# A change to a kernel

A Trainium2 kernel in raw Bass. Each change is traced through the code before it is run; then its result is given, and at the end why.

## The inputs

From the reference program:

~~~python
kernel_name = 'mk_xattn_ffn_d2_seqx_r2_65d3b3'
~~~

The reference program's inputs, by name, type and shape:

~~~text
x: float32 [16, 100, 512]
ctx_1024: float32 [16, 722, 512]
mask_BxS2_bf0: bool [16, 722]
mask_BxS2_bk1: bool [16, 722]
L0_xattn_wq: float32 [512, 512]
L0_xattn_wk: float32 [512, 512]
L0_xattn_wv: float32 [512, 512]
L0_xattn_wo: float32 [512, 512]
L0_xattn_bo: float32 [512]
L0_ffn_norm_w: float32 [512]
L0_ffn_gate_w: float32 [8, 512]
L0_ffn_gate_b: float32 [8]
L0_ffn_mlp1_w: float32 [8, 1024, 512]
L0_ffn_mlp1_b: float32 [8, 1024]
L0_ffn_mlp2_w: float32 [8, 512, 512]
L0_ffn_mlp2_b: float32 [8, 512]
L1_xattn_U_w: float32 [512, 512]
L1_xattn_D_param: float32 [1, 512]
L1_ffn_wg: float32 [512, 8]
L1_ffn_W1: float32 [8, 512, 2048]
L1_ffn_b1: float32 [8, 2048]
L1_ffn_W2: float32 [8, 2048, 512]
L1_ffn_b2: float32 [8, 512]
~~~

## The kernel

This version passes the check below. Parts that the changes do not touch are left out, as marked.

~~~python
from contextlib import ExitStack
import numpy as np
import concourse.bass as bass
from concourse import mybir
F32 = mybir.dt.float32
F32R = mybir.dt.float32r
I32 = mybir.dt.int32
U8 = mybir.dt.uint8
ALU = mybir.AluOpType
ACT = mybir.ActivationFunctionType
AX = mybir.AxisListType
P = 128
BATCH, Q, D = 16, 100, 512
KEYS = 722
KH = KEYS // 2
KTILES = -(-KEYS // P)
KLAST = KEYS - (KTILES - 1) * P
DC = D // P
HEADS, HD = 16, 32
HPC = P // HD
TOKENS = BATCH * Q
GROUPS = 4
GT = TOKENS // GROUPS
BPG = BATCH // GROUPS
# ... lines 25 to 27 left out
BLK = 256
# ... lines 29 to 43 left out
        self.eng, self.sem, self.value = eng, sem, 0
# ... lines 45 to 48 left out
class Scope(ExitStack):
# ... lines 50 to 57 left out
    def sb(self, name, shape, dt=F32):
        return self.enter_context(self.nc.sbuf_tensor(f"{self.stage}_{name}", shape, dt))
    def ps(self, name, shape, dt=F32):
        return self.enter_context(self.nc.psum_tensor(f"{self.stage}_{name}", shape, dt))
    def sem(self, name):
        self.signals.append(self.nc.alloc_semaphore(f"{self.stage}_{name}"))
        return self.signals[-1]
    def sems(self, name, n):
        return [self.sem(f"{name}{i}") for i in range(n)]
def load_constants(nc, io, k):
    with Scope(nc, "const") as s:
# ... lines 69 to 71 left out
        with nc.Block() as block:
# ... lines 73 to 77 left out
            def _(pool):
# ... lines 79 to 83 left out
                step(pool.affine_select(out=k.before[:, :], in_=k.ones[:, :], compare_op=ALU.is_gt, fill=0.0,
# ... lines 85 to 130 left out
def high(act, dst, src, func=ACT.Copy):
    return act.activation(dst, src, func)
def low(eng, dst, src, upper):
    return eng.tensor_tensor(dst, src, upper.bitcast(F32), ALU.subtract)
# ... lines 135 to 137 left out
def norm_and_project(nc, io, k, name, weight, w_parts, out, steps, source=None, cleared=()):
    with Scope(nc, name) as s:
# ... lines 140 to 145 left out
        whole = s.sb("whole", [P, 2, GT])
# ... lines 147 to 149 left out
        w_loaded, w_h_ready, w_l_ready = s.sem("w_loaded"), s.sem("w_h_ready"), s.sem("w_l_ready")
# ... lines 151 to 155 left out
        proj_done, acc_free = s.sem("proj_done"), s.sem("acc_free")
        part_h_ready, part_l_ready = s.sem("part_h_ready"), s.sem("part_l_ready")
        out_stored = s.sem("out_stored")
        with nc.Block() as block:
            @block.sync
            def _(sp):
                for g in range(GROUPS):
                    at = slice(g * BPG, (g + 1) * BPG)
                    if source is not None:
                        sp.dma_start(k.x[:, at, :], source[:, at, :]).then_inc(x_loaded[g], 16)
# ... lines 166 to 170 left out
                for dst in cleared:
                    flat = dst.rearrange("(p r) d -> p (r d)", p=P)
                    for at in range(0, flat.shape[1], width):
                        sp.dma_start(flat[:, at:at + width], zeros[:, :]).then_inc(zeros_stored, 16)
# ... lines 175 to 184 left out
            def _(pool):
# ... lines 186 to 188 left out
                low(pool, w_parts[1][:, :, :], w[:, :, :], w_parts[0][:, :, :]).then_inc(w_l_ready, 1)
            @block.vector
            def _(dve):
                step = Chain(dve, own)
                dve.sem_inc(turned_free, 2)
                if source is not None:
# ... lines 195 to 206 left out
                def lower_rows(b, half):
                    dve.wait_ge(rows_h_ready, b + 1)
                    at = bass.ds(b * Q, Q)
                    low(dve, rows_l[:, :, at], turned[:, half, 0:DC * Q].rearrange("p (c q) -> p c q", c=DC),
                        rows_h[:, :, at]).then_inc(turned_free, 1)
# ... lines 212 to 215 left out
                dve.sem_inc(acc_free, DC)
                dve.sem_inc(part_l_ready, 2)
                def take(g, m):
                    dve.wait_ge(proj_done, g * DC + (m + 1))
                    dve.wait_ge(part_l_ready, g * DC + (m + 1))
                    steps(dve, whole[:, m % 2, :], acc[:, m, 0:GT], m).then_inc(acc_free, 1)
                def lower_out(g, m):
                    dve.wait_ge(part_h_ready, g * DC + (m + 1))
                    at = bass.ds(g * GT, GT)
                    low(dve, parts[1][:, m, at], whole[:, m % 2, :], parts[0][:, m, at]).then_inc(part_l_ready, 1)
# ... lines 226 to 242 left out
            def _(act):
                def upper_rows(b, half):
                    act.wait_ge(turn_done, b + 3)
                    high(act, rows_h[:, :, bass.ds(b * Q, Q)],
                         turned[:, half, 0:DC * Q].rearrange("p (c q) -> p c q", c=DC)).then_inc(rows_h_ready, 1)
                def group(g, more):
                    for m in range(DC):
# ... lines 250 to 252 left out
                        high(act, parts[0][:, m, bass.ds(g * GT, GT)], whole[:, m % 2, :]).then_inc(part_h_ready, 1)
                def upper_weights():
                    act.wait_ge(w_loaded, 16)
                    high(act, w_parts[0][:, :, :], w[:, :, :]).then_inc(w_h_ready, 1)
                if source is not None:
# ... lines 258 to 260 left out
                if source is None:
# ... lines 262 to 268 left out
            def _(pe):
                def turn(b, half):
                    pe.wait_ge(norm_done, b + 1)
                    pe.wait_ge(turned_free, b + 1)
                    for c in range(DC):
                        mm = pe.transpose(turned[:, half, c * Q:(c + 1) * Q],
                                          rows[:, half, c * P:(c + 1) * P], k.ident[0:Q, 0:Q])
                    mm.then_inc(turn_done, 1)
                def group(g, more):
                    pe.wait_ge(turned_free, 2 + BPG + g * BPG)
                    for m in range(DC):
                        if more:
                            turn((g + 1) * BPG + m, m % 2)
                        pe.wait_ge(acc_free, g * DC + (m + 1))
                        for c in range(DC):
                            cols, at = slice(m * P, (m + 1) * P), bass.ds(g * GT, GT)
                            mm = times(pe, acc[:, m, 0:GT], [part[:, c, cols] for part in w_parts],
                                       (rows_h[:, c, at], rows_l[:, c, at]), c == 0, c == DC - 1)
                        mm.then_inc(proj_done, 1)
                pe.sem_inc(turn_done, 2)
                for b in range(BPG):
                    turn(b, b % 2)
                pe.wait_ge(w_l_ready, 1)
                with pe.Fori(0, GROUPS - 1) as g:
                    group(g, True)
                group(GROUPS - 1, False)
def row(t, b):
    return t[:, bass.ds(b, 1), :].rearrange("p a d -> p (a d)")
def first_attention(nc, io, k):
    SIDES = ((0, KEYS // 2 + 1), (KEYS // 2 + 1, KEYS // 2 - 1))
    N = SIDES[0][1]
    TRIPLE = 3 * HD
    K_CHUNKS = 2 * DC
    CHUNKS = K_CHUNKS + KTILES
    FIRST = 2
    assert CHUNKS + FIRST <= HEADS
    PER = CHUNKS + 1
    PAIR = 2 * HPC
# ... lines 307 to 314 stand in the diff
        wo = s.sb("wo", [P, DC, D])
        bo = s.sb("bo", [Q, D])
# ... lines 317 to 322 stand in the diff
        neg_max = s.sb("neg_max", [Q, 2])
        total = s.sb("total", [Q, 2])
        inv_total = s.sb("inv_total", [Q, 2])
        probs = s.sb("probs", [Q, 2, KEYS])
        probs_t = s.sb("probs_t", [P, 2, KTILES, Q])
        out_t = s.sb("out_t", [P, DC, Q])
        x = s.sb("x", [Q, 2, D])
        scores = s.ps("scores", [P, 2, 2, D])
        turned = s.ps("turned", [P, 2, D])
        heads_out = s.ps("heads_out", [P, D])
        proj = s.ps("proj", [P, D])
        wk_loaded, wv_loaded, wo_loaded, w_h_ready, w_l_ready = (
# ... lines 335 to 340 stand in the diff
        turn_done, probs_t_ready, values_done = s.sem("turn_done"), s.sem("probs_t_ready"), s.sem("values_done")
        out_t_ready, prepared_psum = s.sem("out_t_ready"), s.sem("prepared_psum")
        x_loaded, x_stored = s.sems("x_loaded", 2), s.sems("x_stored", 2)
        summed = s.sem("summed")
        bo_added, x_added = s.sem("bo_added"), s.sem("x_added")
        PACKED = 16 * 3 * HPC
        def index(b, c):
            return CHUNKS + PER * b + c
        def k_index(c):
            return c if c < K_CHUNKS // 2 else c - KTILES
        def bank(n, c):
            return heads_out if n is None and c % 2 else proj
        def side_keys(side):
            return slice(SIDES[side][0], sum(SIDES[side]))
        def scores_of(h):
            return scores[0:Q, h % 2, :, :].rearrange("p s n -> p (s n)")[:, 2:2 * D]\
                .rearrange("p (s n) -> p s n", s=2)[:, :, 0:N - 1]
        with nc.Block() as block:
            @block.sync
            def _(sp):
                def load_ctx(b):
                    sp.dma_start(ctx_t[:, :, :], io["ctx_t"][bass.ds(b, 1)].rearrange("a p c n -> p (a c) n"))\
                      .then_inc(ctx_loaded, 16)
                def load_q(b, half):
                    for group, part in enumerate(PARTS[0]):
                        for j in range(HPC):
                            dst = q_pack[group * HD:(group + 1) * HD, half, :, :].bitcast(F32)\
                                .rearrange("p (m j) q -> p j m q", j=HPC)[:, j, :, :]
                            sp.dma_start(dst, io["q_parts"][part, j * HD:(j + 1) * HD, :, bass.ds(b * Q, Q)])\
                              .then_inc(q_loaded[half], 16)
                def pack(pair):
                    for j in range(HPC):
                        for group, part in enumerate(PARTS[1]):
                            dst = k_pack[group * HD:(group + 1) * HD, pair * PAIR:(pair + 1) * PAIR, :].bitcast(F32)\
                                .rearrange("p (m j) n -> p j m n", j=HPC)[:, j, :, :]
                            sp.dma_start(dst, keys[part][j * HD:(j + 1) * HD, :, :].bitcast(F32))\
                              .then_inc(packed[pair], 16)
                def load_x(b, half):
                    sp.dma_start(x[:, half, :], row(io["x"], b)).then_inc(x_loaded[half], 16)
                sp.dma_start(vals[:, 0, 0:DC, :], io["wk"]).then_inc(wk_loaded, 16)
                load_ctx(0)
                sp.dma_start(vals[:, 1, 0:DC, :], io["wv"]).then_inc(wv_loaded, 16)
                load_q(0, 0)
                load_q(1, 1)
                sp.dma_start(wo[:, :, :], io["wo"]).then_inc(wo_loaded, 16)
                sp.dma_start(bo[:, :], io["bo"].partition_broadcast(Q)).then_inc(wo_loaded, 16)
                load_x(0, 0)
                load_x(1, 1)
                sp.wait_ge(ctx_l_ready, 2)
                load_ctx(1)
# ... lines 391 to 397 stand in the diff
                        sp.wait_ge(ctx_l_ready, 2 * b + 4)
# ... lines 399 to 405 stand in the diff
                    sp.wait_ge(x_added, b + 1)
                    sp.dma_start(row(io["x1"], b), x[:, half, :]).then_inc(x_stored[half], 16)
                    if after:
                        sp.wait_ge(x_stored[half], 16 * i + 16)
                        load_x(b + 2, half)
                with sp.Fori(0, BATCH // 2 - 1) as i:
                    for half in range(2):
                        batch(2 * i + half, i, half, True, True)
                batch(BATCH - 2, BATCH // 2 - 1, 0, True, False)
                batch(BATCH - 1, BATCH // 2 - 1, 1, False, False)
                for half in range(2):
                    sp.wait_ge(x_stored[half], 16 * (BATCH // 2))
            @block.gpsimd
            def _(pool):
                def split_side(b, side):
                    pool.wait_ge(ctx_h_ready, 2 * b + (side + 1))
                    at = side_keys(side)
                    low(pool, ctx_l[:, :, at], ctx_t[:, :, at], ctx_h[:, :, at]).then_inc(ctx_l_ready, 1)
                def add_bo(i, half):
                    pool.wait_ge(x_loaded[half], 16 * i + 16)
                    pool.tensor_tensor(x[:, half, :], x[:, half, :], bo[:, :], ALU.add).then_inc(bo_added, 1)
                for side in range(2):
                    split_side(0, side)
                pool.wait_ge(wo_loaded, 32)
                add_bo(0, 0)
                for side in range(2):
                    split_side(1, side)
                add_bo(0, 1)
                with pool.Fori(0, BATCH // 2 - 1) as i:
                    for half in range(2):
                        for side in range(2):
                            split_side(2 * i + (half + 2), side)
                        add_bo(i + 1, half)
                pool.wait_ge(bo_added, BATCH)
            @block.tensor
            def _(pe):
                def make_chunk(n, c, half):
                    kind, m, side = order[c]
                    out = bank(n, c)
                    if n is not None:
                        pe.wait_ge(bank_free, index(n, c) + 1)
                    elif c:
                        pe.wait_ge(bank_free, c)
                    if kind == "k":
                        w = SIDES[side][1]
                        for d in range(DC):
                            mm = times(pe, out[:, 0:w], [part[:, d, m * P:(m + 1) * P] for part in wk],
                                       [part[:, d, side_keys(side)] for part in (ctx_h, ctx_l)], d == 0, d == DC - 1)
                    else:
                        w = P if m < KTILES - 1 else KLAST
# ... lines 456 to 458 left out
                    mm.then_inc(proj_done, 1)
                def make_scores(g, h, half):
                    pe.matmul(scores[0:Q, h % 2, 0, 2:2 + N], q_pack[:, half, h, :], k_pack[:, h, 0:N],
                              start=True, stop=True)
                    pe.matmul(scores[0:Q, h % 2, 1, 0:N], q_pack[:, half, h, :], k_pack[:, h, KEYS - N:KEYS],
                              start=True, stop=True).then_inc(scores_done, 1)
                def turn(g, h):
                    pe.wait_ge(probs_ready, g + 1)
                    pe.wait_ge(probs_t_ready, g + 1)
                    for t in range(KTILES):
                        n = P if t < KTILES - 1 else KLAST
# ... lines 470 to 472 left out
                def times_values(g, h, half):
                    pe.wait_ge(probs_t_ready, g + 2)
                    m, j = divmod(h, HPC)
                    for t in range(KTILES):
                        n = P if t < KTILES - 1 else KLAST
                        mm = pe.matmul(heads_out[HD * j:HD * (j + 1), m * Q:(m + 1) * Q],
                                       vals[0:n, half, t, h * HD:(h + 1) * HD], probs_t[0:n, h % 2, t, :],
                                       start=(t == 0), stop=(t == KTILES - 1), tile_position=(0, HD * j))
                    mm.then_inc(values_done, 1)
                def project_out(b, n):
                    pe.wait_ge(out_t_ready, b + 2)
                    pe.wait_ge(bank_free, n + 1)
                    for c in range(DC):
                        mm = pe.matmul(proj[0:Q, :], out_t[:, c, :], wo[:, c, :], start=(c == 0), stop=(c == DC - 1))
                    mm.then_inc(proj_done, 1)
                def step(b, i, h, half, more):
                    g = b * HEADS + h
                    if h <= HEADS - 2:
                        if h + 1 == PAIR:
                            pe.wait_ge(packed[1], PACKED * b + PACKED)
                        pe.wait_ge(exp_done, g)
                        make_scores(g + 1, h + 1, half)
                    elif more:
                        if h == HEADS - 1:
                            pe.wait_ge(packed[0], PACKED * b + 2 * PACKED)
                            pe.wait_ge(q_loaded[1 - half], (16 * 3 * HPC) * (i + half) + 16 * 3 * HPC)
                        pe.wait_ge(exp_done, g)
                        make_scores(g + 1, h + 1 - HEADS, 1 - half)
                    if more and FIRST <= h < FIRST + CHUNKS:
                        c = h - FIRST
# ... lines 503 to 505 left out
                def finish_step(b, h, half, more):
                    g = b * HEADS + h
                    if h < HEADS or more:
                        turn(g, h % HEADS)
# ... lines 510 to 512 left out
                def batch(b, i, half, more):
                    for h in range(FIRST, HEADS + 1):
                        step(b, i, h, half, more)
                        finish_step(b, h, half, more)
                    if more:
                        step(b + 1, None, 1, 1 - half, more)
                        project_out(b, index(b, CHUNKS))
                        finish_step(b + 1, 1, 1 - half, True)
                    else:
                        project_out(b, index(b, 0))
                pe.sem_inc(turn_done, 2)
                pe.sem_inc(values_done, 2)
                pe.wait_ge(prepared_psum, 1)
                pe.wait_ge(w_l_ready, 1)
                pe.wait_ge(ctx_l_ready, 1)
                for c in range(CHUNKS):
                    if c == 2:
                        pe.wait_ge(ctx_l_ready, 2)
                    if c == K_CHUNKS // 2:
                        pe.wait_ge(w_l_ready, 2)
                    make_chunk(None, c, 0)
                pe.wait_ge(packed[0], PACKED)
                pe.wait_ge(q_loaded[0], 16 * 3 * HPC)
                pe.wait_ge(wo_loaded, 32)
                make_scores(0, 0, 0)
                make_scores(1, 1, 0)
                turn(0, 0)
                pe.wait_ge(bank_free, 1 + CHUNKS)
                step(0, None, 1, 0, True)
                finish_step(0, 1, 0, True)
                with pe.Fori(0, BATCH // 2 - 1) as i:
                    for half in range(2):
                        batch(2 * i + half, i, half, True)
                batch(BATCH - 2, BATCH // 2 - 1, 0, True)
                batch(BATCH - 1, BATCH // 2 - 1, 1, False)
            @block.scalar
# ... lines 549 to 568 stand in the diff
                    act.activation(probs[:, h % 2, :].rearrange("p (s n) -> p s n", s=2), scores_of(h),
                                   ACT.Exp, bias=neg_max[:, h % 2:h % 2 + 1],
                                   accum_out=total[:, h % 2:h % 2 + 1]).then_inc(exp_done, 1)
                def copy_turned(g, h):
                    act.wait_ge(turn_done, g + 3)
                    act.wait_ge(values_done, g + 1)
                    act.activation(probs_t[:, h % 2, :, :].rearrange("p (s t) q -> p s (t q)", s=2),
                                   turned[:, :, 0:3 * Q], ACT.Copy).then_inc(probs_t_ready, 1)
                def split_side(b, side):
                    act.wait_ge(ctx_loaded, 16 * b + 16)
                    at = side_keys(side)
                    high(act, ctx_h[:, :, at], ctx_t[:, :, at]).then_inc(ctx_h_ready, 1)
                def step(b, h, half, more, after):
                    if h <= HEADS - 2 or more:
                        exponentials(b * HEADS + (h + 1), (h + 1) % HEADS)
                    if more and FIRST <= h < FIRST + CHUNKS:
                        take_chunk(b, h - FIRST, b * K_CHUNKS + K_CHUNKS, 1 - half)
                    if h < HEADS or more:
                        copy_turned(b * HEADS + h, h % HEADS)
                    if after and h - FIRST == side_free[0]:
                        act.wait_ge(proj_done, index(b, side_free[0]))
                        split_side(b + 2, 0)
                def batch(b, half, more, after):
                    for h in range(FIRST, HEADS + 1):
                        step(b, h, half, more, after)
                    if more:
                        step(b + 1, 1, 1 - half, True, False)
                    if after:
                        act.wait_ge(proj_done, index(b, side_free[1]))
                        split_side(b + 2, 1)
                act.wait_ge(wk_loaded, 16)
                high(act, wk[0][:, :, :], vals[:, 0, 0:DC, :]).then_inc(w_h_ready, 1)
                for side in range(2):
                    split_side(0, side)
                act.wait_ge(wv_loaded, 16)
# ... lines 604 to 614 stand in the diff
                    for half in range(2):
                        batch(2 * i + half, half, True, True)
                batch(BATCH - 2, 0, True, False)
                batch(BATCH - 1, 1, False, False)
            @block.vector
            def _(dve):
                def maximum(g, h):
                    dve.wait_ge(scores_done, g + 1)
                    dve.tensor_reduce(neg_max[:, h % 2:h % 2 + 1], scores_of(h), AX.XY, ALU.max,
                                      negate=True).then_inc(max_ready, 1)
                def divide(g, h):
                    one = slice(h % 2, h % 2 + 1)
                    dve.wait_ge(exp_done, g + 1)
                    dve.reciprocal(inv_total[:, one], total[:, one]).then_inc(inv_done, 1)
# ... lines 629 to 646 stand in the diff
                    if turns and h == HEADS:
                        divide(g, h % HEADS)
                    if scored:
                        maximum(g + 1, (h + 1) % HEADS)
# ... lines 651 to 657 stand in the diff
                           .then_inc(out_t_ready, 1)
                def add_output(b, n, half):
                    dve.wait_ge(proj_done, n + 1)
                    dve.wait_ge(bo_added, b + 1)
                    dve.tensor_tensor(x[:, half, :], proj[0:Q, :], x[:, half, :], ALU.add).then_inc(summed, 1)
                    dve.wait_ge(summed, b + 1)
                    dve.sem_inc(bank_free, 1)
                    row_stats(dve, k, b, x[:, half, :]).then_inc(x_added, 1)
                def batch(b, half, more):
                    for h in range(FIRST, HEADS + 1):
                        step(b, h, half, more)
                    if more:
# ... lines 670 to 675 stand in the diff
                for i, w in enumerate((wk, wv)):
# ... lines 677 to 685 stand in the diff
                step(0, 1, 0, True)
                with dve.Fori(0, BATCH // 2 - 1) as i:
                    for half in range(2):
                        batch(2 * i + half, half, True)
                batch(BATCH - 2, 0, True)
                batch(BATCH - 1, 1, False)
                dve.wait_ge(x_added, BATCH)
def norm_and_route(nc, io, k, name, h_all, logits, gate, rms, source=None):
    with Scope(nc, name) as s:
        n = NormBuffers(s)
        w = s.sb("w", [P, DC, E])
        rows = s.sb("rows", [Q, 2, D])
        h = s.sb("h", [Q, 2, D]) if rms else rows
        weight = s.sb("weight", [Q, D])
        rows_t = s.sb("rows_t", [P, 2, DC, Q])
        turned = s.ps("turned", [P, 2, D])
        acc = s.ps("acc", [P, 2, D])
        w_loaded, own = s.sem("w_loaded"), s.sem("own")
        root_ask, root_done = s.sem("root_ask"), s.sem("root_done")
        norm_done, h_done, turn_done = s.sem("norm_done"), s.sem("h_done"), s.sem("turn_done")
        turned_out, logits_done, logits_out, kept = (
            s.sem("turned_out"), s.sem("logits_done"), s.sem("logits_out"), s.sem("kept"))
        x_added = s.sem("x_added")
        x_loaded = s.sems("x_loaded", GROUPS)
        with nc.Block() as block:
            @block.sync
            def _(sp):
                if source is not None:
                    for g in range(GROUPS):
                        at = slice(g * BPG, (g + 1) * BPG)
                        sp.dma_start(k.x[:, at, :], source[:, at, :]).then_inc(x_loaded[g], 16)
                sp.dma_start(w[:, :, :], io[gate]).then_inc(w_loaded, 16)
                sp.dma_start(weight[:, :], io["norm_w"].partition_broadcast(Q)).then_inc(w_loaded, 16)
            @block.vector
            def _(dve):
# ... lines 721 to 730 left out
                dve.sem_inc(logits_out, 2)
# ... lines 732 to 745 left out
                for g in range(GROUPS):
                    if source is not None:
# ... lines 748 to 759 left out
            def _(pool):
                if not rms:
                    return
                pool.sem_inc(x_added, 2)
# ... lines 764 to 770 left out
            def _(act):
# ... lines 772 to 776 left out
                act.sem_inc(turned_out, 2)
                act.sem_inc(kept, 2)
                with act.Fori(0, BATCH // 2) as i:
                    for half in range(2):
                        b = 2 * i + half
                        act.wait_ge(h_done if rms else norm_done, b + 1)
                        act.activation(row(h_all, b), h[:, half, :], ACT.Copy).then_inc(kept, 1)
                        act.wait_ge(turn_done, b + 3)
                        act.wait_ge(logits_done, b + 1)
                        act.activation(rows_t[:, half, :, :],
                                       turned[:, half, 0:DC * Q].rearrange("p (c q) -> p c q", c=DC),
                                       ACT.Copy).then_inc(turned_out, 1)
                act.wait_ge(kept, 2 + BATCH)
            @block.tensor
            def _(pe):
                pe.sem_inc(turn_done, 2)
                pe.sem_inc(logits_done, 2)
# ... lines 794 to 828 left out
def route(nc, io, k, r, name, top, bias):
    with Scope(nc, name) as s:
# ... lines 831 to 836 left out
        both = s.sb("both", [Q, BATCH, E])
        earlier = s.sb("earlier", [Q, BATCH + 1, E])
# ... lines 839 to 852 left out
        with nc.Block() as block:
            @block.sync
            def _(sp):
                if bias is not None:
# ... lines 857 to 861 left out
            def _(pe):
                pe.wait_ge(hot_ready, 1)
                flat = both[:, :, :].rearrange("p b e -> p (b e)")
                before = earlier[:, 0:BATCH, :].rearrange("p b e -> p (b e)")
                pe.matmul(rank[0:Q, 0:BATCH * E], k.before[0:Q, 0:Q], flat, start=True, stop=False)
                pe.matmul(rank[0:Q, 0:BATCH * E], k.ones[0:Q, 0:Q], before, start=False, stop=True)
# ... lines 868 to 877 left out
            def _(dve):
                step = Chain(dve, own)
                if bias is not None:
# ... lines 881 to 971 left out
def gather_outputs(nc, k, r, name, top, outputs, out):
    with Scope(nc, name) as s:
# ... lines 974 to 976 left out
        with nc.Block() as block:
# ... lines 978 to 985 left out
            def _(dve):
                step = Chain(dve, own)
                for b in range(BATCH):
# ... lines 989 to 996 left out
                    if out is None:
# ... lines 998 to 1000 left out
                if out is None:
                    dve.wait_ge(stats_done, BATCH)
            if out is not None:
# ... lines 1004 to 1009 left out
def second_attention(nc, io, k, wu):
    SIDES = ((0, KEYS // 2 + 1), (KEYS // 2 + 1, KEYS // 2 - 1))
    assert all(n % 2 == 0 for _, n in SIDES)
# ... lines 1013 to 1015 left out
    with Scope(nc, "xattn1") as s:
# ... lines 1017 to 1020 left out
        ctx = s.sb("ctx", [P, KTILES, D])
        ctx_h, ctx_l = (s.sb(n, [P, KTILES, D], F32R) for n in ("ctx_h", "ctx_l"))
# ... lines 1023 to 1027 left out
        probs_h, probs_l = (s.sb(n, [P, KTILES, Q], F32R) for n in ("probs_h", "probs_l"))
# ... lines 1029 to 1051 left out
        def chunk(c):
            side, m = divmod(c, DC)
            return side, m, slice(SIDES[side][0], sum(SIDES[side]))
        with nc.Block() as block:
            @block.sync
            def _(sp):
# ... lines 1058 to 1061 left out
                def load(b):
                    wait(sp, ctx_l_ready, b)
                    rows = io["ctx"][bass.ds(b, 1)].rearrange("a n d -> (a n) d")
                    sp.dma_start(ctx[:, 0:KTILES - 1, :],
                                 rows[0:KEYS - KLAST, :].rearrange("(t p) d -> p t d", p=P)).then_inc(ctx_loaded, 16)
                    sp.dma_start(ctx[0:KLAST, KTILES - 1, :], rows[KEYS - KLAST:KEYS, :]).then_inc(ctx_loaded, 16)
# ... lines 1068 to 1088 left out
            def _(pe):
                def step(b, half, now, next_, after):
                    for c in range(CHUNKS if next_ else 0):
                        side, m, keys = chunk(c)
# ... lines 1093 to 1095 left out
                        for d in range(DC):
                            mm = times(pe, hid[:, c % 2, 0:SIDES[side][1]], [w[:, d, m * P:(m + 1) * P] for w in wu],
                                       (ctx_t_h[:, d, keys], ctx_t_l[:, d, keys]), d == 0, d == DC - 1)
# ... lines 1099 to 1101 left out
                    if now:
# ... lines 1103 to 1107 left out
                        for t in range(KTILES):
                            n = P if t < KTILES - 1 else KLAST
                            mm = times(pe, mixed[0:Q, :], (probs_h[0:n, t, :], probs_l[0:n, t, :]),
                                       (ctx_h[0:n, t, :], ctx_l[0:n, t, :]), t == 0, t == KTILES - 1)
                        mm.then_inc(mixed_done, 1)
                    if next_:
# ... lines 1114 to 1116 left out
                        for side, (at, n) in enumerate(SIDES):
                            for d in range(DC):
                                mm = times(pe, scores[0:Q, side, 0:n], [part[:, 1 - half, d, :] for part in up],
                                           (uq_h[:, d, at:at + n], uq_l[:, d, at:at + n]), d == 0, d == DC - 1)
                        mm.then_inc(scores_done, 1)
                def turn(b):
                    pe.wait_ge(exp_done, b + 1)
                    wait(pe, probs_l_ready, b)
                    for t in range(KTILES):
                        n = P if t < KTILES - 1 else KLAST
# ... lines 1127 to 1132 left out
            def _(pool):
                def step(b, half, now, next_, after):
# ... lines 1135 to 1137 left out
                    low(pool, ctx_l[:, :, :], ctx[:, :, :], ctx_h[:, :, :]).then_inc(ctx_l_ready, 1)
# ... lines 1139 to 1141 left out
            def split_side(b, side, eng, make, loaded, ready):
                keys = slice(SIDES[side][0], sum(SIDES[side]))
                eng.wait_ge(*loaded)
                wait(eng, uq_done, CHUNKS * b + ((side + 1) * DC - CHUNKS))
                make(keys).then_inc(ready, 1)
            @block.scalar
            def _(act):
                def upper_side(b, half, side):
                    split_side(b, side, act, lambda keys: high(act, ctx_t_h[:, :, keys], ctx_t[:, half, :, keys]),
                               (ctx_t_loaded[half], raw_count(b, half)), ctx_t_h_ready)
                def step(b, half, now, next_, after):
                    for c in range(CHUNKS if next_ else 0):
                        side, m, keys = chunk(c)
                        act.wait_ge(uq_done, CHUNKS * b + (CHUNKS + c + 1))
                        high(act, uq_h[:, m, keys], hid[:, c % 2, 0:SIDES[side][1]], ACT.Relu).then_inc(uq_h_ready, 1)
                        if c == 0 and now:
                            exponentials(b)
# ... lines 1159 to 1162 left out
                    if now and not next_:
                        exponentials(b)
                        upper_probs(b)
                    if next_:
                        wait(act, mixed_done, b + 1)
                        act.wait_ge(ctx_loaded, 32 * b + 64)
                        high(act, ctx_h[:, :, :], ctx[:, :, :]).then_inc(ctx_h_ready, 1)
                def exponentials(b):
                    act.wait_ge(own, OWN * b + 3)
                    act.activation(probs[:, :], masked[:, :], ACT.Exp, bias=neg_peak[:, :],
                                   accum_out=total[:, :]).then_inc(exp_done, 1)
                def upper_probs(b):
                    act.wait_ge(turn_done, b + 1)
                    high(act, probs_h[:, :, :].rearrange("p (s t) q -> p s (t q)", s=2), turned[:, :, 0:3 * Q])\
# ... lines 1177 to 1182 left out
            def _(dve):
                def lower_side(b, half, side):
                    split_side(b, side, dve, lambda keys: low(dve, ctx_t_l[:, :, keys], ctx_t[:, half, :, keys], ctx_t_h[:, :, keys]),
                               (ctx_t_h_ready, 2 * b + (side + 1)), ctx_t_l_ready)
                def lower_probs(b):
                    dve.wait_ge(probs_h_ready, b + 1)
                    low(dve, probs_l[:, :, :].rearrange("p (s t) q -> p s (t q)", s=2), turned[:, :, 0:3 * Q],
                        probs_h[:, :, :].rearrange("p (s t) q -> p s (t q)", s=2)).then_inc(probs_l_ready, 1)
                    dve.reciprocal(inv_total[:, :], total[:, :]).then_inc(own, 1)
                def step(b, half, now, next_, after):
                    for c in range(CHUNKS if next_ else 0):
                        side, m, keys = chunk(c)
                        dve.wait_ge(uq_h_ready, CHUNKS * b + (CHUNKS + c + 1))
                        dve.scalar_tensor_tensor(uq_l[:, m, keys], hid[:, c % 2, 0:SIDES[side][1]], 0.0,
                                                 uq_h[:, m, keys].bitcast(F32), ALU.max, ALU.subtract)\
# ... lines 1198 to 1209 left out
                    if next_:
# ... lines 1211 to 1214 left out
                        for side, (at, n) in enumerate(SIDES):
                            ins = dve.tensor_tensor(masked[:, at:at + n], scores[0:Q, side, 0:n], hide[:, at:at + n], ALU.add)
# ... lines 1217 to 1224 left out
                dve.sem_inc(uq_l_ready, 2)
                dve.memset(turned[:, :, :], 0.0).then_inc(prepared, 1)
                dve.memset(ctx[:, KTILES - 1, :], 0.0).then_inc(prepared, 1)
# ... lines 1228 to 1233 left out
def experts(nc, io, ident, name, blocks, gated, block_expert):
# ... lines 1235 to 1243 left out
    with Scope(nc, name) as s:
# ... lines 1245 to 1274 left out
        def each_ahead(j, last, do):
            for c in range(CH):
                nj, nc_ = ahead(j, c)
                if not (last and nj is not j):
                    do(nj, nc_)
        with nc.Block() as block:
# ... lines 1281 to 1301 left out
            def _(pe):
# ... lines 1303 to 1339 left out
                pe.sem_inc(chunk_done, RING)
                pe.sem_inc(turn_done, 1)
# ... lines 1342 to 1345 left out
            def make_lower(eng, j, c):
                eng.wait_ge(upper_ready[c % RING], used(j, c))
                low(eng, lower[:, c % RING, :], raw[:, c % RING, :], upper[:, c % RING, :])\
                    .then_inc(lower_ready[c % RING], 1)
            @block.gpsimd
            def _(pool):
# ... lines 1352 to 1354 left out
                for c in POOLS:
                    pool.sem_inc(lower_ready[c], 1)
# ... lines 1357 to 1362 left out
            def _(act):
                def make_upper(j, c):
                    act.wait_ge(raw_loaded[c % RING], 16 * used(j, c))
                    act.wait_ge(chunk_done, j * CH + (c + 1))
                    high(act, upper[:, c % RING, :], raw[:, c % RING, :]).then_inc(upper_ready[c % RING], 1)
                def copy_turned(j):
                    act.wait_ge(turn_done, j + 2)
                    high(act, rows_h[:, :, :], turned[:, :, :]).then_inc(rows_h_ready, 1)
                def chunk_of(j, c, last):
# ... lines 1372 to 1374 left out
                    elif c < PAIRS:
# ... lines 1376 to 1383 left out
                    if not (last and nj is not j) and not urgent:
                        make_upper(nj, nc_)
                    if c < PAIRS and gated:
                        act.wait_ge(act_made, j * PAIRS + (c + 1))
                        high(act, act_h[:, c, :], act_f[:, c % 2, 0:BLK]).then_inc(act_h_ready, 1)
                    if not (last and nj is not j) and urgent:
# ... lines 1390 to 1400 left out
                act.sem_inc(stored, 16)
# ... lines 1402 to 1411 left out
            def _(dve):
# ... lines 1413 to 1415 left out
                def split_turned(j):
                    dve.wait_ge(rows_h_ready, j + 1)
                    low(dve, rows_l[:, :, :], turned[:, :, :], rows_h[:, :, :]).then_inc(rows_l_ready, 1)
                def lower_act(j, c):
                    if gated:
                        whole, upper_part, part = act_f[:, c % 2, 0:BLK], act_h[:, c, :], act_l[:, c, :]
                    else:
                        whole = act_f[:, c % 2, :]
                        upper_part, part = (a[:, 2 * c:2 * c + 2, :].rearrange("p s n -> p (s n)") for a in (act_h, act_l))
                    dve.wait_ge(act_h_ready, j * PAIRS + (c + 1))
                    low(dve, part, whole, upper_part).then_inc(act_ready, 1)
                def block_of(j, last):
                    for c in range(CH):
# ... lines 1429 to 1444 left out
                        elif c < PAIRS:
                            dve.wait_ge(act_made, j * TILES + (2 * c + 2))
                            dve.sem_inc(hidden_free, 1)
# ... lines 1448 to 1452 left out
                        for late in [c - 1, c] if gated and c == PAIRS - 1 else [] if gated and c == PAIRS - 2 else [c]:
                            nj, nc_ = ahead(j, late)
                            if not (last and nj is not j):
# ... lines 1456 to 1466 left out
                for c in range(RING):
                    if c not in POOLS:
                        dve.sem_inc(lower_ready[c], 1)
                dve.sem_inc(rows_l_ready, 1)
                dve.sem_inc(y_ready, 2)
                dve.sem_inc(hidden_free, 4)
                if not gated:
                    dve.sem_inc(act_ready, 2)
# ... lines 1475 to 1482 left out
def build(nc, io, stop=99):
    with ExitStack() as whole:
        def sb(name, shape, dt=F32):
            return whole.enter_context(nc.sbuf_tensor(name, shape, dt))
# ... lines 1487 to 1489 left out
        k.before = sb("before", [P, P])
# ... lines 1491 to 1568 left out
def scratch(nc):
    shapes = {"x1": [Q, BATCH, D], "q_parts": [2, P, DC, TOKENS], "up_parts": [2, P, DC, TOKENS],
              "slots0": [SLOTS0, D], "results0": [SLOTS0, D], "slots1": [SLOTS1 + TOKENS, D], "results1": [SLOTS1, D]}
    return {n: nc.dram_tensor(n, shape, F32, kind="Internal").ap() for n, shape in shapes.items()}
def kernel(**inputs):
# ... lines 1574 to 1577 left out
    io = {n[3:]: nc.dram_tensor(n, v.shape, mybir.dt.from_np(v.dtype), kind="ExternalInput").ap() for n, v in arrays.items()}
    io.update(scratch(nc))
    io["out"] = nc.dram_tensor("out", [BATCH, Q, D], F32, kind="ExternalOutput").ap()
# ... lines 1581 to 1583 left out
~~~

## The check

Each version is built for the chip and then run in the instruction-level simulator with its race detector on. The run must end, and the outputs must be finite and agree with the reference within bounds. A version can fail by a data race, a semaphore race, a deadlock, NaN or inf, wrong values, a read of memory that it has not written, or a refusal by the build. The simulator fills memory that was never written with NaN and refuses most reads of bytes that still belong to an earlier tile.

## Change 1, to the kernel above

~~~diff
--- before.py
+++ after.py
@@ -307,8 +307,6 @@
     order = [("k", 0, 0), ("k", 1, 0), ("k", 0, 1), ("k", 1, 1)] + [("v", t, 0) for t in range(KTILES)] + \
             [("k", 2, 0), ("k", 3, 0), ("k", 2, 1), ("k", 3, 1)]
     side_free = [12, 14]
-    pair_made = [4, 14]
-    pair_packed = [max(made, (i + 1) * PAIR - FIRST - 1) for i, made in enumerate(pair_made)]
     PARTS = (0, 1, 0), (0, 0, 1)
     with Scope(nc, "xattn0") as s:
         wk, wv = ([s.sb(f"{n}{i}", [P, DC, D], F32R) for i in range(2)] for n in ("wk", "wv"))
@@ -317,6 +315,7 @@
         ctx_t = s.sb("ctx_t", [P, DC, KEYS])
         ctx_h, ctx_l = (s.sb(n, [P, DC, KEYS], F32R) for n in ("ctx_h", "ctx_l"))
         keys = [s.sb(n, [P, 2, KEYS], F32R) for n in ("keys_h", "keys_l")]
+        k_raw = s.sb("k_raw", [P, 2, N])
         k_pack = s.sb("k_pack", [TRIPLE, HEADS, KEYS], F32R)
         q_pack = s.sb("q_pack", [TRIPLE, 2, HEADS, Q], F32R)
         vals = s.sb("vals", [P, 2, KTILES, D])
@@ -335,6 +334,7 @@
             s.sem("wk_loaded"), s.sem("wv_loaded"), s.sem("wo_loaded"), s.sem("w_h_ready"), s.sem("w_l_ready"))
         ctx_loaded, ctx_h_ready, ctx_l_ready = s.sem("ctx_loaded"), s.sem("ctx_h_ready"), s.sem("ctx_l_ready")
         proj_done, bank_free, k_h_ready = s.sem("proj_done"), s.sem("bank_free"), s.sem("k_h_ready")
+        k_l_ready = s.sem("k_l_ready")
         packed, q_loaded = s.sems("packed", 2), s.sems("q_loaded", 2)
         scores_done, max_ready = s.sem("scores_done"), s.sem("max_ready")
         exp_done, inv_done, probs_ready = s.sem("exp_done"), s.sem("inv_done"), s.sem("probs_ready")
@@ -391,7 +391,7 @@
                 for pair in range(2):
                     if pair:
                         sp.wait_ge(packed[0], PACKED)
-                    sp.wait_ge(bank_free, pair_made[pair] + 1)
+                    sp.wait_ge(k_l_ready, 2 + (pair + 1) * K_CHUNKS // 2)
                     pack(pair)
                 def batch(b, i, half, more, after):
                     if after:
@@ -399,7 +399,10 @@
                         load_ctx(b + 2)
                     if more:
                         for pair in range(2):
-                            sp.wait_ge(bank_free, index(b, pair_packed[pair]) + 1)
+                            if pair == 0:
+                                sp.wait_ge(max_ready, b * HEADS + (PAIR + 1))
+                            else:
+                                sp.wait_ge(k_l_ready, b * K_CHUNKS + (2 * K_CHUNKS + 2))
                             pack(pair)
                             if pair and after:
                                 load_q(b + 2, half)
@@ -549,20 +552,17 @@
             def _(act):
                 def take_chunk(n, c, b_k, half):
                     kind, m, side = order[c]
-                    if kind == "v" and n is None:
-                        return
                     act.wait_ge(proj_done, (index(n, c) if n is not None else c) + 1)
                     if kind == "k":
-                        pair = m // 2
-                        if n is not None and m % 2 == 0 and side == 0:
-                            act.wait_ge(packed[1 - pair], PACKED * n + (PACKED if pair == 0 else 2 * PACKED))
-                        elif m == 2 and side == 0:
-                            act.wait_ge(packed[0], PACKED)
-                        high(act, keys[0][:, m % 2, side_keys(side)], bank(n, c)[:, 0:SIDES[side][1]])\
-                            .then_inc(k_h_ready, 1)
+                        w = SIDES[side][1]
+                        act.wait_ge(k_l_ready, b_k + (k_index(c) + 1))
+                        dst, src = k_raw[:, k_index(c) % 2, 0:w], bank(n, c)[:, 0:w]
                     else:
                         w = P if m < KTILES - 1 else KLAST
-                        act.activation(vals[0:w, half, m, :], proj[0:w, :], ACT.Copy).then_inc(bank_free, 1)
+                        if n is None:
+                            act.wait_ge(w_l_ready, 2)
+                        dst, src = vals[0:w, half, m, :], bank(n, c)[0:w, :]
+                    act.activation(dst, src, ACT.Copy).then_inc(bank_free, 1)
                 def exponentials(g, h):
                     act.wait_ge(max_ready, g + 1)
                     act.wait_ge(turn_done, g + 1)
@@ -604,11 +604,11 @@
                 high(act, wv[0][:, :, :], vals[:, 1, 0:DC, :]).then_inc(w_h_ready, 1)
                 for c in range(CHUNKS):
                     take_chunk(None, c, 0, 0)
+                exponentials(0, 0)
+                exponentials(1, 1)
                 for side in range(2):
                     act.wait_ge(proj_done, side_free[side])
                     split_side(1, side)
-                exponentials(0, 0)
-                exponentials(1, 1)
                 copy_turned(0, 0)
                 step(0, 1, 0, True, False)
                 with act.Fori(0, BATCH // 2 - 1) as i:
@@ -629,18 +629,20 @@
                     dve.wait_ge(inv_done, g + 1)
                     dve.tensor_scalar(probs[:, h % 2, :], probs[:, h % 2, :], inv_total[:, one], None,
                                       ALU.mult).then_inc(probs_ready, 1)
-                def take_chunk(n, c, half):
+                def split_chunk(n, c):
                     kind, m, side = order[c]
                     if kind == "k":
-                        before = n * K_CHUNKS + K_CHUNKS if n is not None else 0
-                        dve.wait_ge(k_h_ready, before + (k_index(c) + 1))
-                        at = side_keys(side)
-                        low(dve, keys[1][:, m % 2, at], bank(n, c)[:, 0:SIDES[side][1]], keys[0][:, m % 2, at])\
-                            .then_inc(bank_free, 1)
-                    elif n is None:
-                        w = P if m < KTILES - 1 else KLAST
-                        dve.wait_ge(proj_done, c + 1)
-                        dve.tensor_copy(vals[0:w, half, m, :], bank(n, c)[0:w, :]).then_inc(bank_free, 1)
+                        number = (n * K_CHUNKS + K_CHUNKS if n is not None else 0) + k_index(c)
+                        pair = m // 2
+                        if n is not None and m % 2 == 0 and side == 0:
+                            dve.wait_ge(packed[1 - pair], PACKED * n + (PACKED if pair == 0 else 2 * PACKED))
+                        elif m == 2 and side == 0:
+                            dve.wait_ge(packed[0], PACKED)
+                        dve.wait_ge(bank_free, (index(n, c) if n is not None else c) + 2)
+                        at, whole = side_keys(side), k_raw[:, k_index(c) % 2, 0:SIDES[side][1]]
+                        dve.tensor_copy(keys[0][:, m % 2, at], whole).then_inc(k_h_ready, 1)
+                        dve.wait_ge(k_h_ready, number + 1)
+                        low(dve, keys[1][:, m % 2, at], whole, keys[0][:, m % 2, at]).then_inc(k_l_ready, 1)
                 def step(b, h, half, more):
                     g = b * HEADS + h
                     turns, scored = h < HEADS or more, h <= HEADS - 2 or more
@@ -651,7 +653,7 @@
                     if turns and h < HEADS:
                         divide(g, h % HEADS)
                     if more and FIRST <= h < FIRST + CHUNKS:
-                        take_chunk(b, h - FIRST, 1 - half)
+                        split_chunk(b, h - FIRST)
                     if h == HEADS:
                         dve.wait_ge(values_done, g + 2)
                         dve.tensor_copy(out_t[:, :, :], heads_out[:, 0:DC * Q].rearrange("p (c q) -> p c q", c=DC))\
@@ -670,6 +672,7 @@
                         step(b + 1, 1, 1 - half, True)
                     add_output(b, index(b, CHUNKS if more else 0), half)
                 dve.sem_inc(bank_free, 1)
+                dve.sem_inc(k_l_ready, 2)
                 dve.sem_inc(probs_t_ready, 1)
                 dve.sem_inc(out_t_ready, 1)
                 dve.memset(turned[:, :, :], 0.0).then_inc(prepared_psum, 1)
@@ -677,9 +680,7 @@
                     dve.wait_ge(w_h_ready, i + 1)
                     low(dve, w[1][:, :, :], vals[:, i, 0:DC, :], w[0][:, :, :]).then_inc(w_l_ready, 1)
                 for c in range(CHUNKS):
-                    if c == K_CHUNKS // 2:
-                        dve.wait_ge(w_l_ready, 2)
-                    take_chunk(None, c, 0)
+                    split_chunk(None, c)
                 maximum(0, 0)
                 maximum(1, 1)
                 divide(0, 0)
~~~

### Trace

1. The hunks, in order.
- `pair_made` and `pair_packed` are removed.
- New SBUF tensor `k_raw` [128, 2, 362], fp32.
- New semaphore `k_l_ready`.
- SP prologue: `pack(pair)` waits on `k_l_ready` in place of `bank_free`.
- SP loop: pack 0 waits on `max_ready`, pack 1 on `k_l_ready`.
- ACT `take_chunk` copies every chunk out of PSUM (k into `k_raw`, v into `vals`) and increments `bank_free`; its `packed` waits go.
- ACT prologue: both `exponentials` move ahead of `split_side(1, side)`.
- DVE `split_chunk` writes `keys[0]` and `keys[1]` from `k_raw` and takes over the `packed` waits.
- The call in `step` is renamed.
- `k_l_ready` starts at 2.
- DVE's prologue wait on `w_l_ready` goes.

Constants: K_CHUNKS 8, CHUNKS 14, PER 15, PAIR 8, PACKED 192, N 362. The k chunks are c = 0..3 and 10..13, with `k_index` 0..7.

2. Space. Bytes per partition: wk and wv 32768, wo 8192, bo 2048, three ctx 34656, keys 11552, k_pack 46208, q_pack 12800, vals 24576, probs 5776, probs_t 4800, out_t 1600, x 4096, statistics 24. That is 189096, and 191992 with `k_raw` (2896). About 208 KiB is usable, which leaves about 20,800 bytes. The kernel-wide tensors are left out, so the full total cannot be formed.

3. Is `bank_free` still unambiguous? It starts at 1 from DVE, issued ahead of the memset behind `prepared_psum`, which PE awaits before any chunk. ACT's copy of chunk n raises it to n+2, the value in `dve.wait_ge(bank_free, ... + 2)`. Prologue c=0 waits for 2, c=13 for 15. Batch 0, c=0: index 14, wait 16. PE waits for 15 before writing `proj`. The other incrementer is `add_output`: `project_out` at index 28 waits for 29 (all chunk copies done), DVE then makes 30, and chunk index 29 waits for 30 on PE. ACT and DVE increments are chained through PE, so each value has one source.

4. Can ACT overwrite a `k_raw` slot that DVE still reads? Number the k chunks K = b_k + k_index. After `low` of K, `k_l_ready` is K+3. ACT waits for K+1, which is `low` of K−2, the last reader of slot K%2. That `low` followed the `k_h_ready` wait on its `tensor_copy`. K=0 and 1 pass on the initial 2. Batch 0, c=0: K=8, wait 9, `low` of 6. Batch 14, c=13: K=127, wait 128, `low` of 125. Eight chunks per batch keep the parity. DVE reads columns 0:362 or 0:360, exactly what ACT wrote.

5. DVE read after write on `keys[0]`: `dve.wait_ge(k_h_ready, number + 1)` stands between the copy and `low`. Only this copy increments `k_h_ready`, once per k chunk, so K+1 names it.

6. Are `keys` overwritten under a pack DMA? Prologue c=10 waits for `packed[0]` ≥ 192. Batch n, c=0 waits for `packed[1]` ≥ 192n+192; c=10 waits for `packed[0]` ≥ 192n+384. A pack is 12 DMAs of 16, so these are full counts. Chunks 1..3 and 11..13 are issued behind those waits. The next pack on the same semaphore is issued only after these waits passed: pack 1 needs `low` of c=13, pack 0 needs a later `maximum`.

7. Pack waits on `k_l_ready`. Prologue: `2 + (pair + 1) * K_CHUNKS // 2` gives 6 and 10, which are `low` of K=3 and K=7. Loop pair 1: 8b+18 is `low` of K=8b+15, chunk 13. It overwrites `k_pack` heads 8..15. PE issues `make_scores` for head 15 in step h=14 and chunk 13 in step h=15. The Trainium skill ("PSUM — Partial Sum Buffer") states that matmuls start and complete in program order, so `proj_done`, the ACT copy and `low` all follow those reads. `load_q(b + 2, half)` is covered by the same chain.

8. Loop pair 0: `sp.wait_ge(max_ready, b * HEADS + (PAIR + 1))`. For b=0 the value 9 comes from `maximum(8)`, which waited for `scores_done` 9, so heads 0..7 of `k_pack` have been read. Are the sources complete? `low` of chunk 3 is issued in DVE step h=5 and `maximum(g=16b+8)` in step h=7. No wait on `k_l_ready` names that `low` before the pack: ACT's next such wait is at chunk 10. The link is DVE's own stream. Between the two stand `maximum(7)`, `reciprocal`, the wait on `inv_done`, and `tensor_scalar`. The Trainium skill ("VectorE: DVE Perf Modes") states that an op does not start until the pipe of the previous one has emptied, but that a next op that is not held starts earlier. It warns that this is no visibility fence for the very next op, and reports that one intervening DVE op removes the stale read. Here three ops and a self-wait intervene, and the DMA waits for the completion of a fourth. By that account the writes have landed. This is the thinnest ordering in the change.

9. `vals[0:w, 0, m]` in the prologue held raw wk. ACT now writes it after `act.wait_ge(w_l_ready, 2)`, which follows both DVE `low` calls, each of which waited on `w_h_ready` from ACT's own read. The removed DVE wait guarded only these writes. In the loop the v copy is as before, since `bank(n, c)` is `proj` there.

10. PSUM banks. While they hold a chunk, ACT alone reads chunk banks now. In the prologue PE waits for `bank_free` ≥ c, the copy of chunk c−2, which used the same bank. `pe.wait_ge(bank_free, 1 + CHUNKS)` still precedes the reuse of `heads_out`. No two engines meet on one bank.

11. Deadlock? Prologue: ACT chunk 12 needs `low` of chunk 10, which needs `packed[0]`, which needs `k_l_ready` 6 and SP past `ctx_l_ready` 2; both come earlier. `exponentials(0, 0)` and `(1, 1)` need `maximum` 0 and 1, which need the scores, which need pack 0, q and wo, and nothing from context 1. `split_side(1, ·)` follows, then PE's chunk at h=2 can run; its waits are left out. Loop: DVE step h issues `maximum(h+1)` before it waits for ACT's copy, and ACT's copy follows `exponentials(h+1)`. ACT's `k_l_ready` wait points two k chunks back. DVE's `packed[0]` wait at h=12 needs `max_ready` from h=7, and SP's earlier `ctx_l_ready` wait was met at the end of the previous batch. Every wait points backwards.

12. Operands. ACT reads fp32 PSUM and writes fp32 SBUF. DVE copies fp32 SBUF into an F32R tile, and `low` has two SBUF inputs, both starting at partition 0. The lower part is the whole minus the upper part as stored, so their sum is the projected key. On how VectorE rounds to float32r the Trainium skill does not say.

13. Weighing. The counts match on first, middle and last trips, and no cycle or unwritten read appears. The riskiest new access is the loop's pack 0 reading `keys` after `low` of chunk 3; it is closed by the `max_ready` wait on a DVE instruction two steps later. Lesser risks are the float32r copy and the unseen space. The version is expected to pass, with a data race as the likeliest failure otherwise.

Verdict before the run: it passes the check (chance of passing: 69 in 100).

### Result

The version passed the check.

## Why change 1 passed

A near version failed with a data race:

~~~text
PsumBankConflict: PSUM bank conflict (core 0): Activation READ(xattn0_proj) and the earlier DVE READ(xattn0_proj) both use PSUM bank 7, partitions 0-31, and nothing orders them: the earlier instruction is DVE instruction #98 and engine Activation is only synchronized with DVE instructions through #96.
Prior Instruction I-4104 : DVE TensorCopy wait:S[xattn0_proj_done]>=1 out=[dt.float32@xattn0_k_raw_set:[[362, 128], [1, 362]]] in=[dt.float32@xattn0_proj_set:[[512, 128], [1, 362]]]  update:S[xattn0_k_raw_ready]++1
[cut]
~~~

From that version to this one (the hunks that bear on the fault; 8 others are left out):

~~~diff
--- before.py
+++ after.py
@@ -552,18 +553,15 @@
                 def take_chunk(n, c, b_k, half):
                     kind, m, side = order[c]
-                    if kind == "v" and n is None:
-                        return
                     act.wait_ge(proj_done, (index(n, c) if n is not None else c) + 1)
                     if kind == "k":
-                        pair = m // 2
-                        if n is not None and m % 2 == 0 and side == 0:
-                            act.wait_ge(packed[1 - pair], PACKED * n + (PACKED if pair == 0 else 2 * PACKED))
-                        elif m == 2 and side == 0:
-                            act.wait_ge(packed[0], PACKED)
-                        high(act, keys[0][:, m % 2, side_keys(side)], bank(n, c)[:, 0:SIDES[side][1]])\
-                            .then_inc(k_h_ready, 1)
+                        w = SIDES[side][1]
+                        act.wait_ge(k_l_ready, b_k + (k_index(c) + 1))
+                        dst, src = k_raw[:, k_index(c) % 2, 0:w], bank(n, c)[:, 0:w]
                     else:
                         w = P if m < KTILES - 1 else KLAST
-                        act.activation(vals[0:w, half, m, :], proj[0:w, :], ACT.Copy).then_inc(bank_free, 1)
+                        if n is None:
+                            act.wait_ge(w_l_ready, 2)
+                        dst, src = vals[0:w, half, m, :], bank(n, c)[0:w, :]
+                    act.activation(dst, src, ACT.Copy).then_inc(bank_free, 1)
                 def exponentials(g, h):
                     act.wait_ge(max_ready, g + 1)
@@ -632,21 +630,18 @@
                     dve.tensor_scalar(probs[:, h % 2, :], probs[:, h % 2, :], inv_total[:, one], None,
                                       ALU.mult).then_inc(probs_ready, 1)
-                def take_chunk(n, c, half):
+                def split_chunk(n, c):
                     kind, m, side = order[c]
                     if kind == "k":
-                        before = n * K_CHUNKS + K_CHUNKS if n is not None else 0
-                        dve.wait_ge(proj_done, (index(n, c) if n is not None else c) + 1)
-                        dve.tensor_copy(k_raw[:, 0:SIDES[side][1]], bank(n, c)[:, 0:SIDES[side][1]])\
-                           .then_inc(k_raw_ready, 1)
-                        dve.wait_ge(k_raw_ready, before + (k_index(c) + 1))
-                        dve.wait_ge(k_h_ready, before + (k_index(c) + 1))
-                        at = side_keys(side)
-                        dve.sem_inc(bank_free, 1)
-                        low(dve, keys[1][:, m % 2, at], k_raw[:, 0:SIDES[side][1]], keys[0][:, m % 2, at])\
-                            .then_inc(k_l_ready, 1)
-                    elif n is None:
-                        w = P if m < KTILES - 1 else KLAST
-                        dve.wait_ge(proj_done, c + 1)
-                        dve.tensor_copy(vals[0:w, half, m, :], bank(n, c)[0:w, :]).then_inc(bank_free, 1)
+                        number = (n * K_CHUNKS + K_CHUNKS if n is not None else 0) + k_index(c)
+                        pair = m // 2
+                        if n is not None and m % 2 == 0 and side == 0:
+                            dve.wait_ge(packed[1 - pair], PACKED * n + (PACKED if pair == 0 else 2 * PACKED))
+                        elif m == 2 and side == 0:
+                            dve.wait_ge(packed[0], PACKED)
+                        dve.wait_ge(bank_free, (index(n, c) if n is not None else c) + 2)
+                        at, whole = side_keys(side), k_raw[:, k_index(c) % 2, 0:SIDES[side][1]]
+                        dve.tensor_copy(keys[0][:, m % 2, at], whole).then_inc(k_h_ready, 1)
+                        dve.wait_ge(k_h_ready, number + 1)
+                        low(dve, keys[1][:, m % 2, at], whole, keys[0][:, m % 2, at]).then_inc(k_l_ready, 1)
                 def step(b, h, half, more):
                     g = b * HEADS + h
~~~

The weak point is the chunk's PSUM bank, `proj` or `heads_out`. The Trainium skill ("PSUM — Partial Sum Buffer") states that two engines on one bank × quadrant collide, read against read included. The message applies the same rule.

In the near version, DVE's `tensor_copy(k_raw[:, 0:SIDES[side][1]], bank(n, c)...)` waited only on `proj_done`. So did ACT's `high(act, keys[0]..., bank(n, c)...)` for chunk 0. One increment released both readers. I-4104 is that DVE copy: `proj_done>=1`, 362 columns, `k_raw_ready++1`. The Activation read is cut from the message and is likely the `high` of chunk 0. DVE's `k_h_ready` wait came after its copy, too late to separate them.

The original kernel also read the bank from both engines, but `dve.wait_ge(k_h_ready, ...)` stood before `low`.

In this version ACT is the sole reader of a chunk: `act.activation(dst, src, ACT.Copy).then_inc(bank_free, 1)`. `split_chunk` takes `whole` from `k_raw` in SBUF, after `dve.wait_ge(bank_free, ... + 2)`. PE rewrites the bank only after `bank_free` shows that copy complete. DVE's remaining read of `proj`, in `add_output`, follows `project_out`, which in batch 0 waits for `bank_free` 29, the copy of chunk index 27. Behaviour on the chip: not run.

The trace in hindsight. The forecast was right. Step 10 decided it ("ACT alone reads chunk banks now"), supported by the `bank_free` count of step 3. Steps 8 and 13 ranked the loop's pack 0 as the riskiest access; the near version's fault lay at the bank instead. Step 2 rested on left-out allocations, step 11 on PE's left-out chunk waits, and step 12 on float32r rounding. The pass settles the space, the absence of a deadlock and the values, and shows that the detector accepts the `max_ready` wait as ordering `low` of chunk 3. That ordering and the rounding on the chip: not run.

To carry over. When a change moves the evacuation of a PSUM bank between ScalarE and VectorE, list every engine that reads the bank and check that, of any two readers on one bank × quadrant, one waits on the other's completion, directly or through another engine. Both waiting on the matmul's semaphore leaves two reads free to collide.
